# A change to a kernel

A Trainium2 kernel in raw Bass. Each change is traced through the code before it is run; then its result is given, and at the end why.

## The inputs

The reference program's inputs, by name, type and shape:

~~~text
x: float32 [128, 32, 256]
ctx_1024: float32 [128, 257, 256]
L0_xattn_Wq: float32 [256, 256]
L0_xattn_bq: float32 [256]
L0_xattn_Wk: float32 [256, 256]
L0_xattn_bk: float32 [256]
L0_xattn_Wv: float32 [256, 256]
L0_xattn_bv: float32 [256]
L0_xattn_Wo: float32 [256, 256]
L0_xattn_bo: float32 [256]
L0_attn_w_Q: float32 [256, 256]
L0_attn_w_K: float32 [256, 256]
L0_attn_w_V: float32 [256, 256]
L0_ffn_router_w: float32 [8, 256]
L0_ffn_w_gate: float32 [8, 512, 256]
L0_ffn_w_up: float32 [8, 512, 256]
L0_ffn_w_down: float32 [8, 256, 512]
L1_xattn_Wq: float32 [256, 256]
L1_xattn_Wo: float32 [256, 256]
L1_attn_W_qkv: float32 [256, 3072]
L1_attn_W_out: float32 [1024, 256]
L1_ffn_weight: float32 [256, 256]
~~~

## The kernel

This version passes the check below. Parts that the changes do not touch are left out, as marked.

~~~python
from contextlib import ExitStack
import numpy as np
import concourse.bass as bass
from concourse import mybir
F32 = mybir.dt.float32
F32R = mybir.dt.float32r
BF16 = mybir.dt.bfloat16
U32 = mybir.dt.uint32
ALU = mybir.AluOpType
ACT = mybir.ActivationFunctionType
AX_X = mybir.AxisListType.X
P = 128
B, T, D = 128, 32, 256
S = 257
S_EVEN = S + 1
KD = D // P
H = 16
BPG = P // T
G = B * T // P
GPS = 4
SB = -(-S // 32)
SP = SB * 32
SG = G // GPS
BPS = BPG * GPS
HPH = H // KD
XD = D // H
HG = 4
E, HID = 8, 512
KH = HID // P
D1 = 64
# ... lines 31 to 37 stand in the diff
CROSS = ("x0", "x1")
SELF = ("s0", "s1")
class Count:
    def __init__(self, nc, stack, name, events, by=1):
        self.sem, self.name, self.by = stack.enter_context(nc.semaphore(name)), name, by
        self.events = list(events)
        self.value = {e: by * (n + 1) for n, e in enumerate(self.events)}
        self.raised = 0
    def at(self, *event):
        assert self.events[self.raised] == event, (self.name, self.events[self.raised], event)
        self.raised += 1
        return self.sem, self.by
class Engine:
    def __init__(self, do):
        self.do, self.seen = do, {}
    def wait_ge(self, count, *event):
        value = count.value[event]
        if self.seen.get(count.name, 0) < value:
            self.do.wait_ge(count.sem, value)
            self.seen[count.name] = value
class Ring:
    def __init__(self, tiles):
        self.tiles, self.n, self.emptied, self.holds = tiles, 0, [None] * len(tiles), {}
    def take(self, what, count, *event):
        slot = self.n % len(self.tiles)
        self.n += 1
        before, self.emptied[slot] = self.emptied[slot], (count, *event)
        self.holds[what] = self.tiles[slot]
        return self.tiles[slot], before
    def __getitem__(self, what):
        return self.holds[what]
class Signals:
    def __init__(self, nc, stack):
        def count(name, events, by=1):
            return Count(nc, stack, name, events, by)
        def cross(*ranges, tags=CROSS):
            return grid(tags, *ranges)
# ... lines 75 to 82 left out
        pieces = [(tag, n, i) for tag, n in self.w_in if n != "o" for i in range(pieces_of(tag, n))]
# ... lines 84 to 91 left out
        self.pad, self.bq = count("pad", cross()), count("bq", [()])
        self.ctx_in = [count(f"ctx_in{i}", cross(g[i::2]), 16) for i in range(2)]
        self.ctx_hi, self.ctx_lo = count("ctx_hi", cross(b)), count("ctx_lo", cross(b))
        self.q_ps, self.q = count("q_ps", cross(s, k)), count("q", cross(s, k, range(2)))
        self.k_ps, self.k = count("k_ps", cross(b, k)), count("k", cross(b, k))
        self.k_placed = [count(f"k_placed{i}", grid(b[i::3], h, range(2)), 16) for i in range(3)]
        self.v_ps = count("v_ps", grid(b, range(2)))
# ... lines 99 to 106 stand in the diff
        self.s_v_ps, self.s_x0 = count("s_v_ps", grid(g)), count("s_x0", grid(g))
        half = range(F1 // 512)
        self.s_v = count("s_v", [("s0", n, 0) for n in g] + grid(("s1",), g, half))
        self.s_score, self.s_max, self.s_shift, self.s_exp, self.s_probT, self.s_sum, self.s_inv, self.s_pv, self.s_out = (
            count("s_" + n, grid(SELF, g)) for n in ("score", "max", "shift", "exp", "probT", "sum", "inv", "pv", "out"))
# ... lines 112 to 135 left out
def grid(*ranges):
    out = [()]
    for r in ranges:
        out = [(*head, x) for head in out for x in r]
# ... lines 140 to 145 stand in the diff
        (lh, ll), (rh, rl) = lhs(k), rhs(k)
        steps += [(lh, rh), (lh, rl), (ll, rh)]
    for n, (a, b) in enumerate(steps):
        last = pe.do.matmul(out, a, b, start=n == 0, stop=n == len(steps) - 1)
    return last
class Split:
    def __init__(self, nc, stack, name, shape):
        self.hi = stack.enter_context(nc.sbuf_tensor(name + "_hi", shape, F32R))
# ... lines 154 to 156 left out
class Weight(Split):
# ... lines 158 to 162 left out
        self.columns = int(np.prod(shape[1:])) // len(stages)
    def load(self, sp):
        for i, stage in enumerate(self.stages):
            sp.do.dma_start(stage[:, 0:self.columns], self.dram[:, i * self.columns:(i + 1) * self.columns]).then_inc(
                *self.s.w_in[self.tag, self.name].at(i))
    def split_hi(self, act):
        for i, stage in enumerate(self.stages):
            c = slice(i * self.columns, (i + 1) * self.columns)
            act.wait_ge(self.s.w_in[self.tag, self.name], len(self.stages) - 1)
            act.do.activation(self.hi[:, c], stage[:, 0:self.columns], ACT.Copy).then_inc(*self.s.w_hi.at(self.tag, self.name, i))
    def split_lo(self, dve):
        for i, stage in enumerate(self.stages):
# ... lines 175 to 177 left out
            dve.do.tensor_tensor(self.lo[:, c], stage[:, 0:self.columns], self.hi[:, c].bitcast(F32), ALU.subtract).then_inc(
# ... lines 179 to 183 left out
    def part(self, k, c0, c1):
        return self.pair(lambda t: t[:, k * self.width + c0:k * self.width + c1])
class LayerNorm:
    def __init__(self, nc, stack, s, tag, X, consts, dest):
        self.s, self.tag, self.X, self.consts, self.dest = s, tag, X, consts, dest
# ... lines 189 to 194 left out
    def take_stats(self, dve, i, j):
        s, tag = self.s, self.tag
        dve.do.bn_stats(self.stats[:, j, :], self.X[:, GPS * i + j, :]).then_inc(*s.ln_stats.at(tag, i, j))
        dve.wait_ge(s.ln_stats, tag, i, j)
        dve.do.bn_aggr(self.mv[:, j, :], self.stats[:, j, :]).then_inc(*s.ln_aggr.at(tag, i, j))
        if j == GPS - 1:
            dve.wait_ge(s.ln_aggr, tag, i, j)
            dve.do.tensor_scalar(self.var[:, :], self.mv[:, :, 1], LN_EPS, None, ALU.add).then_inc(*s.ln_var.at(tag, i))
# ... lines 203 to 214 left out
    def turn(self, pe, i, k, ring):
        bank, emptied = ring.take(("xT", i, k), self.s.xT_lo, self.tag, i, k)
# ... lines 217 to 222 left out
    def at(self, t, i, k):
        return t[:, k, :] if t.shape[2] == GPS * P else t[:, k, i * GPS * P:(i + 1) * GPS * P]
    def keep_hi(self, act, i, k, ring, dest=None):
        act.wait_ge(self.s.ln_T, self.tag, i, k)
        act.do.activation(self.at((dest or self.dest).hi, i, k), ring["xT", i, k][:, :], ACT.Copy).then_inc(
# ... lines 228 to 237 left out
class CrossAttention:
    def __init__(self, nc, stack, s, tag, X, ctx, consts, mats, biases, first):
        self.s, self.tag, self.X, self.ctx, self.consts, self.biases, self.first = s, tag, X, ctx, consts, biases, first
        def sb(name, shape, dt=F32):
            return stack.enter_context(nc.sbuf_tensor(f"{name}_{tag}", shape, dt))
        def split(name, shape):
            return Split(nc, stack, f"{name}_{tag}", shape)
        self.xT = split("xT", [P, KD, GPS * P])
        self.ln = LayerNorm(nc, stack, s, tag, X, consts, self.xT)
        self.q = [sb(f"q{i}", [P, KD, BPS, 2, T]) for i in range(2)]
# ... lines 248 to 273 stand in the diff
            self.w[n].load(sp)
        sp.do.dma_start(self.w_out[:, :, :], self.w_out_dram).then_inc(*s.w_in[tag, "o"].at(0))
        def load_ctx(g):
            if g >= 2:
# ... lines 278 to 283 stand in the diff
                sp.wait_ge(s.v, tag, b - 3, 1)
            for m in range(KD):
                for x in range(2):
                    i = 2 * m + x
                    for j in range(2):
                        sp.do.dma_start(self.kP[b % 3][i * T:(i + 1) * T, j, :],
                                        self.kT[b % 3][64 * j + x:64 * (j + 1):2, m, :]).then_inc(*s.k_placed[b % 3].at(b, i, j))
        load_ctx(0)
        load_ctx(1)
# ... lines 293 to 301 stand in the diff
        s, tag, w, banks = self.s, self.tag, self.w, self.banks
        def project_q(n, m):
            bank, emptied = banks.take(("q", n, m), s.q, tag, n, m, 1)
# ... lines 305 to 308 left out
            split_product(pe, bank[:, :], lambda k: w["q"].part(k, m * P, (m + 1) * P),
                          lambda k: self.xT.pair(lambda t: t[:, k, :]), KD).then_inc(*s.q_ps.at(tag, n, m))
        def project_k(b, m):
            bank, emptied = banks.take(("k", b, m), s.k, tag, b, m)
# ... lines 313 to 321 left out
        def project_v(b, j):
            bank, emptied = banks.take(("v", b, j), s.v, tag, b, j)
# ... lines 324 to 329 left out
            split_product(pe, bank[:, 0:SP], lambda k: w["v"].part(k, j * P, (j + 1) * P),
                          lambda k: self.ctxT[b % 3].pair(lambda t: t[:, k, :]), KD).then_inc(*s.v_ps.at(b, j))
        def scores(b):
            pe.wait_ge(s.k, tag, b, KD - 1)
            pe.wait_ge(s.q, tag, b // BPS, KD - 1, 1)
            if b:
                pe.wait_ge(s.exp, tag, b - 1, HG - 1)
# ... lines 337 to 369 stand in the diff
            project_q(0, m)
        for b in range(2):
            if not self.v_is_k:
                for half in range(2):
# ... lines 374 to 393 stand in the diff
                project_q(n, j - 8)
    def scalar(self, act):
        s, tag, banks = self.s, self.tag, self.banks
        def q(n, m):
            act.wait_ge(s.q_ps, tag, n, m)
            if n >= 2:
                act.wait_ge(s.score, tag, (n - 1) * BPS - 1)
            if self.biases:
                act.wait_ge(s.bq)
            for x in range(2):
                act.do.activation(self.q[n % 2][:, m, :, x, :], banks["q", n, m][:, :].rearrange("p (s q) -> p s q", q=T),
                                  ACT.Identity, bias=self.bq[:, m, x:x + 1] if self.biases else 0.0,
                                  scale=self.consts["pair_scale"][:, x:x + 1]).then_inc(*s.q.at(tag, n, m, x))
        def ctx_hi(b):
# ... lines 408 to 411 left out
            act.do.activation(self.ctxT[b % 3].hi[:, :, 0:S], self.ctx_in[g % 2][:, :, j, :], ACT.Copy).then_inc(
                *s.ctx_hi.at(tag, b))
        def k(b):
            n = SP if self.v_is_k else S
            if b >= 3:
                act.wait_ge(s.score, tag, b - 3)
                if self.v_is_k:
                    act.wait_ge(s.k_placed[b % 3], b - 3, HG - 1, 1)
            for m in range(KD):
                act.wait_ge(s.k_ps, tag, b, m)
                out, src = self.kT[b % 3][:, m, 0:n], banks["k", b, m][:, 0:n]
                if self.biases:
                    act.do.activation(out, src, ACT.Identity, bias=self.biases["k"][:, m:m + 1]).then_inc(*s.k.at(tag, b, m))
                else:
                    act.do.activation(out, src, ACT.Copy).then_inc(*s.k.at(tag, b, m))
        def exponentials(b):
            if b >= 2:
                act.wait_ge(s.inv, tag, b - 2)
            if b >= 3:
                act.wait_ge(s.prob_T, tag, b - 3)
            for r in range(HG):
# ... lines 433 to 438 stand in the diff
        for piece in range(KD):
            self.ln.keep_hi(act, 0, piece, banks)
        for b in range(3):
            ctx_hi(b)
        for m in range(KD):
# ... lines 444 to 451 stand in the diff
                exponentials(i)
            if i + 2 < B:
# ... lines 454 to 459 left out
    def vector(self, dve):
        s, tag, banks = self.s, self.tag, self.banks
        def find_max(b, half):
            dve.wait_ge(s.score, tag, b)
            if b >= 2:
                dve.wait_ge(s.exp, tag, b - 2, HG - 1)
            r = slice(2 * half, 2 * half + 2)
# ... lines 467 to 475 stand in the diff
            else:
                for j in range(2):
                    dve.wait_ge(s.v_ps, b, j)
                    dve.do.transpose(out[:, j], banks["v", b, j][:, 0:SP].rearrange("p (n t) -> p n t", t=T)).then_inc(
# ... lines 480 to 513 stand in the diff
            dve.do.memset(t.lo[:, :, S:SP].bitcast(F32), 0.0)
        for t in self.prob:
            ins = dve.do.memset(t[:, :, S:SP], 0.0)
        ins.then_inc(*s.pad.at(tag))
        if self.biases:
            for m in range(KD):
                ins = dve.do.tensor_scalar(self.bq[:, m, :], self.consts["pair_scale"][:, :], self.biases["q"][:, m:m + 1], None,
                                           ALU.mult)
# ... lines 522 to 528 left out
        for piece in range(KD):
            self.ln.keep_lo(dve, 0, piece, banks)
        dve.wait_ge(s.pad, tag)
# ... lines 532 to 548 stand in the diff
                normalise(i)
            if n < SG and j in (4, 5):
                dve.wait_ge(s.q_ps, tag, n - 1, KD - 1)
                self.ln.keep_lo(dve, n, j - 4, banks)
            if n < SG and j in (1, 2):
                dve.wait_ge(s.x_in[n])
                for half in range(GPS // 2):
                    self.ln.take_stats(dve, n, (j - 1) * (GPS // 2) + half)
            if n < SG and j == 3:
                self.ln.scale(dve, n)
    def gpsimd(self, pool):
# ... lines 560 to 567 left out
                                  self.ctxT[b % 3].hi[:, :, 0:S].bitcast(F32), ALU.subtract).then_inc(*s.ctx_lo.at(tag, b))
        def normalise(b):
            pool.wait_ge(s.inv, tag, b)
# ... lines 571 to 581 stand in the diff
            if n < SG and j == 2:
# ... lines 583 to 593 stand in the diff
        self.cells = cells
        self.column = {head(r, n): (r * self.NH + n) * T for r in range(R) for n in range(self.NH)}
class SelfSoftmax:
# ... lines 597 to 619 left out
    def softmax(self, dve, g):
        s, tag, t, e = self.s, self.tag, self.t, g % 2
        R, NH = self.order.R, self.order.NH
        src = self.score
# ... lines 624 to 628 left out
        if self.bound is not None:
# ... lines 630 to 634 left out
            src = self.cell(t["shifted"][e][:, :])
        dve.do.tensor_reduce(self.stat(t["neg_max"][e][:, :]), src, AX_X, ALU.max, negate=True).then_inc(*s.s_max.at(tag, g))
        dve.wait_ge(s.s_max, tag, g)
        dve.do.tensor_tensor(self.cell(t["shifted"][e][:, :]), src,
                             self.stat(t["neg_max"][e][:, :]).unsqueeze(3).to_broadcast([P, R, NH, T]), ALU.add).then_inc(
# ... lines 640 to 643 left out
        dve.do.transpose(t["probT"][e][:, :], t["prob"][e][:, :]).then_inc(*s.s_probT.at(tag, g))
        dve.do.tensor_reduce(t["sums"][e][:, :], t["prob"][e][:, :].rearrange("p (h q) -> p h q", q=T), AX_X, ALU.add).then_inc(
            *s.s_sum.at(tag, g))
        dve.wait_ge(s.s_sum, tag, g)
        own, sums = self.order.cells(t["inv"][e][:, :]), self.stat(t["sums"][e][:, :])
        if len(own.shape) == 4:
            sums = sums.rearrange("p r (m e) -> p r m e", m=own.shape[2])
        dve.do.reciprocal(own, sums).then_inc(*s.s_inv.at(tag, g))
    def weigh(self, pe, g, out, v, dv):
        s, tag, probT = self.s, self.tag, self.t["probT"][g % 2]
        pe.wait_ge(s.s_probT, tag, g)
        for h in range(H):
            c0 = self.order.column[h]
            for b in range(BPG):
                rows = slice(b * T, (b + 1) * T)
# ... lines 659 to 664 left out
class SelfAttention0:
    def __init__(self, nc, stack, s, X, consts, mats):
        self.s, self.X, self.consts = s, X, consts
        tag = self.tag = "s0"
        def sb(name, shape, dt=F32):
            return stack.enter_context(nc.sbuf_tensor(f"{name}_{tag}", shape, dt))
# ... lines 671 to 678 left out
        self.add = [sb(f"add{i}", [P, D]) for i in range(2)]
# ... lines 680 to 682 left out
        self.banks = Ring([stack.enter_context(nc.psum_tensor(f"ps_{i}_{tag}", [P, 512], F32)) for i in range(2)])
# ... lines 684 to 692 left out
    def tensor(self, pe):
        s, tag, banks, w = self.s, self.tag, self.banks, self.w
        def project(i, name, m):
            kept, done = (s.s_qT, s.s_qT_ps) if name == "q" else (s.s_kT, s.s_kT_ps)
            bank, emptied = banks.take((name, i, m), kept, i, m)
# ... lines 698 to 704 left out
        def project_v(g):
            i, j = g // GPS, g % GPS
            bank, emptied = banks.take(("v", g), s.s_v, tag, g, 0)
# ... lines 708 to 710 left out
            split_product(pe, bank[:, 0:D], lambda k: self.xT[i % 2].pair(lambda a: a[:, k, j * P:(j + 1) * P]),
                          lambda k: w["v"].part(k, 0, D), KD).then_inc(*s.s_v_ps.at(g))
        def q_k(g):
            q, k, c0 = self.qT[g // GPS % 2], self.kT[g // GPS % 2], g % GPS * P
            rows = lambda r: slice(r * T, (r + 1) * T)
# ... lines 716 to 742 left out
    def scalar(self, act):
        s, tag, banks = self.s, self.tag, self.banks
        def keep_qk(i, name, m):
# ... lines 746 to 749 left out
            if name == "q":
                act.do.activation(self.qT[i % 2][:, m, :], banks[name, i, m][:, :], ACT.Copy).then_inc(*kept.at(i, m))
# ... lines 752 to 769 left out
        for g in range(G + 1):
            i, j = g // GPS, g % GPS
            if g < G:
# ... lines 773 to 775 left out
                act.do.activation(self.v[g % 2][:, :], banks["v", g][:, 0:D], ACT.Copy).then_inc(*s.s_v.at(tag, g, 0))
# ... lines 777 to 784 left out
        s, tag, banks = self.s, self.tag, self.banks
# ... lines 786 to 833 left out
        self.s, self.mats = s, mats
        keep = lambda n, shape, dt=F32: stack.enter_context(nc.sbuf_tensor(f"{n}_moe", shape, dt))
        self.xT = Split(nc, stack, "xT_moe", [P, KD, B * T])
        self.share, self.logit, self.prob, self.hot = (keep(n, [P, G, E]) for n in ("share", "logit", "prob", "hot"))
# ... lines 838 to 860 left out
class Router:
    def __init__(self, nc, stack, s, X, consts, mats, tiles):
        self.s, self.consts, self.tiles = s, consts, tiles
        def sb(name, shape, dt=F32):
            return stack.enter_context(nc.sbuf_tensor(f"{name}_moe", shape, dt))
# ... lines 866 to 868 left out
        self.banks = Ring([stack.enter_context(nc.psum_tensor(f"ps_{i}_moe", [P, 512], F32)) for i in range(4)])
# ... lines 870 to 873 left out
    def tensor(self, pe):
        s, banks = self.s, self.banks
        def logits(i):
            bank, emptied = banks.take(("logitT", i), s.logitT, i)
# ... lines 878 to 884 left out
            bank, emptied = banks.take(("logit", i), s.logit, i)
# ... lines 886 to 899 left out
        s, banks = self.s, self.banks
# ... lines 901 to 936 left out
class Experts:
    def __init__(self, nc, stack, s, X, consts, tiles):
        self.s, self.X, self.consts, self.tiles = s, X, consts, tiles
        def sb(name, shape, dt=F32):
            return stack.enter_context(nc.sbuf_tensor(f"{name}_moe", shape, dt))
# ... lines 942 to 944 left out
        self.gate_banks, self.up_banks, self.y_banks = (
            [stack.enter_context(nc.psum_tensor(f"ps_{n}{i}_moe", [P, 512], F32)) for i in range(c)]
# ... lines 947 to 1077 left out
class BitLinear:
    def __init__(self, nc, stack, s, X, consts, weight, banks, out):
        self.s, self.X, self.consts, self.weight, self.banks, self.out = s, X, consts, weight, banks, out
        def sb(name, shape, dt=F32):
            return stack.enter_context(nc.sbuf_tensor(f"{name}_bit", shape, dt))
        self.w32 = sb("w32", [P, KD * D])
        self.row = sb("row", [P, 1])
# ... lines 1085 to 1096 left out
        bank, _ = self.banks.take("bit_w", self.s.bit_w, 1)
# ... lines 1098 to 1157 left out
    def turn(self, pe, g):
        bank, emptied = self.banks.take(("z", g), self.s.bit_zT, g)
# ... lines 1160 to 1171 left out
    def product(self, pe, g):
        bank, emptied = self.banks.take(("bit_y", g), self.s.bit_x, g)
# ... lines 1174 to 1181 left out
    def add(self, dve, g):
        dve.wait_ge(self.s.bit_y_ps, g)
        dve.wait_ge(self.s.bit_back, g // GPS)
        dve.do.scalar_tensor_tensor(out=self.X[:, g, :], in0=self.banks["bit_y", g][:, 0:D], scalar=self.back[:, g:g + 1],
                                    in1=self.X[:, g, :], op0=ALU.mult, op1=ALU.add).then_inc(*self.s.bit_x.at(g))
class SelfAttention1:
    def __init__(self, nc, stack, s, X, consts, mats, out):
        self.s, self.X, self.consts = s, X, consts
        tag = self.tag = "s1"
        def sb(name, shape, dt=F32):
            return stack.enter_context(nc.sbuf_tensor(f"{name}_{tag}", shape, dt))
# ... lines 1193 to 1201 left out
        self.attn = sb("attn", [P, F1])
# ... lines 1203 to 1207 left out
        self.banks = Ring([stack.enter_context(nc.psum_tensor(f"ps_{i}_{tag}", [P, 512], F32)) for i in range(4)])
# ... lines 1209 to 1212 left out
        flat = lambda a: a[:, :, :].rearrange("p a b -> p (a b)")
# ... lines 1214 to 1232 left out
    def tensor(self, pe):
        s, tag, banks, ident = self.s, self.tag, self.banks, self.consts["ident"]
        def project(g, i, c):
            n, j = g // GPS, g % GPS
            if i == 2:
                bank, emptied = banks.take(("qkv", g, i, c), s.s_v, tag, g, c)
            else:
                bank, emptied = banks.take(("qkv", g, i, c), s.r_swap, g, i, c)
# ... lines 1241 to 1244 left out
            split_product(pe, bank[:, :], lambda k: self.xT[n % 2].pair(lambda a: a[:, k, j * P:(j + 1) * P]),
                          lambda k: self.wqkv[i].part(k, c * 512, (c + 1) * 512), KD).then_inc(*s.r_qkv_ps.at(g, i, c))
        def turn(g, i, c):
            bank, emptied = banks.take(("rot", g, i, c), s.r_qkT, g, i, c)
            src = self.rot[self.turns(g, i, c)][:, :, :].rearrange("p h d -> p (h d)")
# ... lines 1250 to 1258 left out
        def turn_out(g, c):
            bank, emptied = banks.take(("attn", g, c), s.a_lo, g, c)
# ... lines 1261 to 1266 left out
        def project_out(g):
            bank, emptied = banks.take(("o", g), s.s_x1, g)
            pe.wait_ge(s.a_hi, g, self.NB - 1)
            pe.wait_ge(s.a_lo, g, self.NB - 1)
            if emptied:
                pe.wait_ge(*emptied)
            self.wout.await_split(pe)
            split_product(pe, bank[:, 0:D], lambda k: self.attnT.pair(lambda a: a[:, k * P:(k + 1) * P]),
                          lambda k: self.wout.part(k, 0, D), F1 // P).then_inc(*s.a_o_ps.at(g))
# ... lines 1276 to 1278 left out
        for g, now, before, out, n, j, done, jd, last in self.steps():
# ... lines 1280 to 1315 left out
    def scalar(self, act):
        s, tag, banks = self.s, self.tag, self.banks
# ... lines 1318 to 1322 left out
        def keep_v(g, c):
# ... lines 1324 to 1326 left out
            act.do.activation(self.v[g % 2][:, c * 512:(c + 1) * 512], banks["qkv", g, 2, c][:, :], ACT.Copy).then_inc(
                *s.s_v.at(tag, g, c))
        def keep_turned(g, i, c):
# ... lines 1330 to 1332 left out
            act.do.activation((self.qT, self.kT)[i][g % 2][:, 4 * c:4 * c + 4, :],
                              banks["rot", g, i, c][:, :].rearrange("p (n q) -> p n q", q=P), ACT.Copy).then_inc(*s.r_qkT.at(g, i, c))
        def attn_hi(g, c):
# ... lines 1336 to 1338 left out
            act.do.activation(self.attnT.hi[:, c * 512:(c + 1) * 512], banks["attn", g, c][:, :], ACT.Copy).then_inc(*s.a_hi.at(g, c))
# ... lines 1340 to 1343 left out
        for g, now, before, out, n, j, done, jd, last in self.steps():
# ... lines 1345 to 1362 left out
    def vector(self, dve):
        s, tag, banks = self.s, self.tag, self.banks
# ... lines 1365 to 1369 left out
        def rotate(g, i, c):
            e, old = self.turns(g, i, c), self.turn_before(g, i, c)
            b3 = banks["qkv", g, i, c][:, :].rearrange("p (h d) -> p h d", d=D1)
            cos = self.consts["cos"][:, :].unsqueeze(1).to_broadcast([P, self.HB, D1])
# ... lines 1374 to 1376 left out
            dve.do.tensor_tensor(self.turned[e][:, :, :], b3, cos, ALU.mult).then_inc(*s.r_turned.at(g, i, c))
            for a in range(2):
                sin = self.consts["sin"][:, a::2].unsqueeze(1).to_broadcast([P, self.HB, D1 // 2])
# ... lines 1380 to 1387 left out
            dve.do.tensor_tensor(self.attnT.lo[:, at], banks["attn", g, c][:, :], self.attnT.hi[:, at].bitcast(F32),
                                 ALU.subtract).then_inc(*s.a_lo.at(g, c))
# ... lines 1390 to 1397 left out
        for g, now, before, out, n, j, done, jd, last in self.steps():
# ... lines 1399 to 1410 left out
            if out:
                dve.wait_ge(s.a_o_ps, g - 2)
                dve.do.tensor_tensor(self.X[:, g - 2, :], self.X[:, g - 2, :], banks["o", g - 2][:, 0:D], ALU.add).then_inc(
# ... lines 1414 to 1428 left out
            if before:
# ... lines 1430 to 1433 left out
                dve.do.tensor_tensor(self.attn[:, :].rearrange("p (h d) -> p h d", d=D1), self.out,
                                     self.t["inv"][(g - 1) % 2][:, :].unsqueeze(2).to_broadcast([P, H, D1]), ALU.mult).then_inc(
# ... lines 1436 to 1438 left out
    def gpsimd(self, pool):
        s = self.s
        def rotate(g, i, c):
# ... lines 1442 to 1446 left out
            pool.do.tensor_tensor(self.rot[e][:, :, :], self.turned[e][:, :, :], self.swapped[e][:, :, :], ALU.add).then_inc(
                *s.r_rot.at(g, i, c))
        self.ln.root(pool, 0)
        for g, now, before, out, n, j, done, jd, last in self.steps():
# ... lines 1451 to 1458 left out
def build(nc, a, out):
    with ExitStack() as stack:
        def sb(name, shape):
            return stack.enter_context(nc.sbuf_tensor(name, shape, F32))
        s = Signals(nc, stack)
        X = sb("X", [P, G, D])
# ... lines 1465 to 1471 stand in the diff
        def load_constants(sp):
            load_x(sp, 0)
            sp.do.dma_start(table[:, :], a["tables"]).then_inc(*s.const_in.at("tables"))
            for n, t in biases.items():
                src = a["b_" + n]
                sp.do.dma_start(t[:, :], src.partition_broadcast(P) if n == "o" else src).then_inc(*s.const_in.at(n))
        def run(stage, first=None):
            with nc.Block() as block:
                @block.tensor
                def _(eng):
# ... lines 1482 to 1486 left out
                def _(eng):
# ... lines 1488 to 1491 left out
                if not isinstance(stage, Experts):
                    @block.gpsimd
                    def _(eng):
# ... lines 1495 to 1497 left out
                def _(eng):
# ... lines 1499 to 1501 left out
                def _(eng):
# ... lines 1503 to 1509 left out
        with ExitStack() as own:
            mats = {n: a["moe_" + n] for n in ("router", "gate", "up", "down")}
# ... lines 1512 to 1520 left out
def tables():
    rows = np.arange(P)
    position = rows % T
    freqs = 1.0 / 10000.0 ** (np.arange(0, D1, 2) / D1)
    angle = (np.arange(T)[:, None].astype(np.float32) * freqs[None, :].astype(np.float32))[position]
    sin = np.repeat(np.sin(angle), 2, axis=1)
    sin[:, 0::2] *= -1.0
    big = np.finfo(np.float32).max
# ... lines 1529 to 1535 stand in the diff
        "numbers": np.tile(np.arange(E), (P, 1)),
        "ones": np.ones((P, P)),
        "of_pair": rows[:, None] // XD % 2 == np.arange(2)[None, :],
        "minus_half": np.full((P, GPS), -0.5),
# ... lines 1540 to 1545 stand in the diff
    def columns(head, d):
        return (head * XD + d).reshape(-1)
# ... lines 1548 to 1570 stand in the diff
    }
    return {n: np.ascontiguousarray(t) for n, t in a.items()}
def kernel(**inputs):
    import concourse.bacc as _bacc
    from concourse.bass_utils import run_bass_kernel_spmd as _run
    nc = _bacc.Bacc("TRN2", target_bir_lowering=False, num_devices=1)
    arrays = {**lay_out({n: np.asarray(t) for n, t in inputs.items()}), **tables()}
    aps = {n: nc.dram_tensor(n, t.shape, F32, kind="ExternalInput").ap() for n, t in arrays.items()}
# ... lines 1579 to 1582 stand in the diff
~~~

## The check

Each version is built for the chip and then run in the instruction-level simulator with its race detector on. The run must end, and the outputs must be finite and agree with the reference within bounds. A version can fail by a data race, a semaphore race, a deadlock, NaN or inf, wrong values, a read of memory that it has not written, or a refusal by the build. The simulator fills memory that was never written with NaN and refuses most reads of bytes that still belong to an earlier tile.

## Change 1, to the kernel above

~~~diff
--- before.py
+++ after.py
@@ -31,7 +31,7 @@
 F1 = H * D1
 LN_EPS = 1e-5
 NEG_INF = -1e9
-TABLES = {"ident": P, "pair_scale": 2, "of_row": 2, "causal": T, "cos": D1, "sin": D1, "numbers": E, "ones": P,
+TABLES = {"ident": P, "pair_scale": 2, "causal": T, "cos": D1, "sin": D1, "numbers": E, "ones": P,
           "minus_half": GPS, "of_pair": T // XD}
 ROUND = 1.5 * 2.0 ** 23
 STAGES = ("x0", "s0", "moe", "x1", "s1")
@@ -99,8 +99,10 @@
         self.v = count("v", grid(("x0",), b, range(2)) + grid(("x1",), b, (1,)))
         self.score, self.neg_max, self.exp = count("score", cross(b)), count("neg_max", cross(b, range(2))), count("exp", cross(b, h))
         self.inv, self.prob, self.prob_T = (count(n, cross(b)) for n in ("inv", "prob", "prob_T"))
-        self.pv, self.attn = count("pv", cross(p)), count("attn", cross(p, range(2)))
-        self.o_ps, self.x_out = count("o_ps", cross(g)), count("x_out", cross(g))
+        self.v_zero, self.v_placed = count("v_zero", cross()), [count(f"v_placed{i}", cross(b[i::4], h), 16) for i in range(4)]
+        self.pv = count("pv", cross(b))
+        self.weighed, self.weighed_T, self.attn = (count(n, cross(p)) for n in ("weighed", "weighed_T", "attn"))
+        self.o_ps, self.x_out = count("o_ps", cross(range(G // 2))), count("x_out", cross(g))
         self.x_bias = count("x_bias", cross(g, tags=("x0",)))
         self.s_qT, self.s_kT = (count(f"s_{n}T", grid(s, k)) for n in "qk")
         self.s_qT_ps, self.s_kT_ps = (count(f"s_{n}T_ps", grid(s, k)) for n in "qk")
@@ -140,6 +142,8 @@
     return out
 def pieces_of(tag, name):
     return 2 if tag == "s1" else 1
+def slot(b):
+    return b % BPS // 8 * 8 + b % 2 * 4 + b % 8 // 2
 def split_product(pe, out, lhs, rhs, pieces):
     steps = []
     for k in range(pieces):
@@ -248,26 +252,25 @@
         self.ctx_in = [sb(f"ctx_in{i}", [P, KD, BPG, S]) for i in range(2)]
         self.ctxT = [split(f"ctxT{i}", [P, KD, SP]) for i in range(3)]
         self.kT = [sb(f"kT{i}", [P, KD, SP]) for i in range(3)]
-        self.v = [sb(f"v{i}", [P, SB, HG * XD]) for i in range(6)]
+        self.v = [sb(f"v{i}", [P, SB, HG * XD]) for i in range(3)]
+        self.v_wide = [sb(f"v_wide{i}", [P, HG, SB, HG * XD]) for i in range(4)]
         self.neg_max = [sb(f"neg_max{i}", [P, HG]) for i in range(2)]
         self.sums = [sb(f"sums{i}", [P, HG]) for i in range(2)]
         self.inv = [sb(f"inv{i}", [P, HG]) for i in range(2)]
         self.prob = [sb(f"prob{i}", [P, HG, SP]) for i in range(3)]
-        self.probT = [sb(f"probT{i}", [P, HG, SP]) for i in range(4)]
-        self.part = sb("part", [P, 2, 2 * T])
-        self.attn = [sb(f"attn{i}", [P, 2, P]) for i in range(2)]
+        self.probT = [sb(f"probT{i}", [P, HG, SP]) for i in range(3)]
+        self.weighed = [sb(f"weighed{i}", [P, P]) for i in range(2)]
+        self.attn = [sb(f"attn{i}", [P, HG, BPG, T]) for i in range(2)]
         self.v_is_k = "v" not in mats
         self.matrices = [n for n in "qkv" if n in mats]
         self.w = {n: Weight(nc, stack, s, tag, n, mats[n], [sb(f"w_in_{n}", [P, KD * D])]) for n in self.matrices}
         self.w.setdefault("k", self.w["q"])
-        self.w_out, self.w_out_dram = sb("w_o", [P, 2, D]), mats["o"]
+        self.w_out, self.w_out_dram = sb("w_o", [P, HG, D]), mats["o"]
         self.bq = sb("bq", [P, KD, 2]) if biases else None
         self.kP = [sb(f"kP{i}", [P, KD, SP]) for i in range(3)] if self.v_is_k else None
         self.ps = stack.enter_context(nc.psum_tensor(f"ps_score_{tag}", [P, HG, 512], F32))
-        self.banks = Ring([stack.enter_context(nc.psum_tensor(f"ps_{i}_{tag}", [P, 512], F32)) for i in range(2)])
-        self.ps_v = stack.enter_context(nc.psum_tensor(f"ps_v_{tag}", [P, 2, 512], F32))
-        self.weighed = self.ps_v[:, :, 0:4 * T].rearrange("p j (r c q) -> p j r c q", c=2, q=T)
-        self.ps_o = self.ps_v[:, 0, 512 - D:512]
+        self.banks = Ring([stack.enter_context(nc.psum_tensor(f"ps_{i}_{tag}", [P, 512], F32)) for i in range(3)])
+        self.ps_v = stack.enter_context(nc.psum_tensor(f"ps_v_{tag}", [P, 2, HG, XD], F32))
     def sync(self, sp):
         s, tag = self.s, self.tag
         for n in self.matrices:
@@ -278,6 +281,15 @@
                 sp.wait_ge(s.ctx_hi, tag, (g - 1) * BPG - 1)
                 sp.wait_ge(s.ctx_lo, tag, (g - 1) * BPG - 1)
             sp.do.dma_start(self.ctx_in[g % 2][:, :, :, :], self.ctx[g]).then_inc(*s.ctx_in[g % 2].at(tag, g))
+        def place_v(b):
+            sp.wait_ge(s.v, tag, b, 1)
+            if b >= 4:
+                sp.wait_ge(s.pv, tag, b - 4)
+            else:
+                sp.wait_ge(s.v_zero, tag)
+            for i in range(HG):
+                rows = slice(i * T, (i + 1) * T)
+                sp.do.dma_start(self.v_wide[b % 4][rows, i, :, :], self.v[b % 3][rows, :, :]).then_inc(*s.v_placed[b % 4].at(tag, b, i))
         def place_k(b):
             sp.wait_ge(s.k, tag, b, KD - 1)
             if b >= 3:
@@ -293,9 +305,13 @@
         if self.first:
             for i in range(1, SG):
                 self.first(sp, i)
+        if self.v_is_k:
+            place_k(0)
+            place_k(1)
         for i in range(B):
-            if self.v_is_k:
-                place_k(i)
+            place_v(i)
+            if self.v_is_k and i + 2 < B:
+                place_k(i + 2)
             if i % BPG == 1 and (i + 7) // BPG < G:
                 load_ctx((i + 7) // BPG)
     def tensor(self, pe):
@@ -337,33 +353,39 @@
             for r in range(HG):
                 rows = slice(r * T, (r + 1) * T)
                 for m in range(KD):
-                    q = self.q[b // BPS % 2][rows, m, b % BPS, :, :].rearrange("p x q -> p (x q)")
+                    q = self.q[b // BPS % 2][rows, m, slot(b), :, :].rearrange("p x q -> p (x q)")
                     ins = pe.do.matmul(self.ps[m * 2 * T:(m + 1) * 2 * T, r, 0:S], q, self.kT[b % 3][rows, m, 0:S],
                                        start=True, stop=True)
             ins.then_inc(*s.score.at(tag, b))
-        def weigh_v(p):
-            pe.wait_ge(s.v, tag, 2 * p + 1, 1)
-            pe.wait_ge(s.prob_T, tag, 2 * p + 1)
-            if p:
-                pe.wait_ge(s.attn, tag, p - 1, 1)
-            if p >= 2 and p % 2 == 0:
-                pe.wait_ge(s.x_out, tag, p // 2 - 1)
-            for c in range(2):
-                b = 2 * p + c
-                for n in range(SB):
-                    for j in range(2):
-                        for i in range(HG):
-                            rows, out = slice(i * T, (i + 1) * T), slice((i ^ j) * T, ((i ^ j) + 1) * T)
-                            ins = pe.do.matmul(self.weighed[out, j, :, c, :], self.v[b % 6][rows, n, j * T:(j + 1) * T],
-                                               self.probT[b % 4][rows, 2 * j:2 * j + 2, n * T:(n + 1) * T],
-                                               start=n == 0, stop=n == SB - 1)
-            ins.then_inc(*s.pv.at(tag, p))
-        def project_out(g):
-            pe.wait_ge(s.attn, tag, 2 * g + 1, 1)
+        def weigh_v(b):
+            pe.wait_ge(s.v_placed[b % 4], tag, b, HG - 1)
+            pe.wait_ge(s.prob_T, tag, b)
+            if b >= 2:
+                pe.wait_ge(s.weighed, tag, b // 2 - 1)
+            for n in range(SB):
+                for r in range(HG):
+                    ins = pe.do.matmul(self.ps_v[r * T:(r + 1) * T, b % 2, :, :], self.probT[b % 3][:, r, n * T:(n + 1) * T],
+                                       self.v_wide[b % 4][:, :, n, r * XD:(r + 1) * XD], start=n == 0, stop=n == SB - 1)
+            ins.then_inc(*s.pv.at(tag, b))
+        def turn_weighed(p):
+            bank, emptied = banks.take(("weighed", p), s.attn, tag, p)
+            pe.wait_ge(s.weighed, tag, p)
+            if emptied:
+                pe.wait_ge(*emptied)
+            pe.do.transpose(bank[:, 0:P], self.weighed[p % 2][:, :], self.consts["ident"][:, :]).then_inc(*s.weighed_T.at(tag, p))
+        def project_out(a):
+            out = [banks.take(("o", 2 * a + c), s.x_out, tag, 2 * a + c) for c in range(2)]
+            pe.wait_ge(s.attn, tag, 4 * a + 3)
             pe.wait_ge(s.w_in[tag, "o"], 0)
-            for j in range(2):
-                ins = pe.do.matmul(self.ps_o, self.attn[g % 2][:, j, :], self.w_out[:, j, :], start=j == 0, stop=j == 1)
-            ins.then_inc(*s.o_ps.at(tag, g))
+            for bank, emptied in out:
+                if emptied:
+                    pe.wait_ge(*emptied)
+            for r in range(HG):
+                for c, (bank, _) in enumerate(out):
+                    rows = slice(c * 2 * T, (c + 1) * 2 * T)
+                    ins = pe.do.matmul(bank[:, 0:D], self.attn[a % 2][rows, r, :, :].rearrange("p k q -> p (k q)"),
+                                       self.w_out[rows, r, :], start=r == 0, stop=r == HG - 1)
+            ins.then_inc(*s.o_ps.at(tag, a))
         for k in range(KD):
             self.ln.turn(pe, 0, k, banks)
         for m in range(KD):
@@ -374,20 +396,22 @@
                     project_v(b, half)
             for m in range(KD):
                 project_k(b, m)
-        for i in range(B + 4):
+        for i in range(B + 6):
             n, j = i // BPS + 1, i % BPS
             if i < B:
                 scores(i)
             if i + 2 < B and not self.v_is_k:
                 for half in range(2):
                     project_v(i + 2, half)
-            if i % 2 == 1 and 3 <= i < B + 3:
-                weigh_v((i - 3) // 2)
+            if 2 <= i < B + 2:
+                weigh_v(i - 2)
             if i + 2 < B:
                 for m in range(KD):
                     project_k(i + 2, m)
-            if i % 4 == 2 and i >= 6:
-                project_out((i - 6) // 4)
+            if i % 2 == 0 and 4 <= i < B + 4:
+                turn_weighed((i - 4) // 2)
+            if i % 8 == 3 and i >= 11:
+                project_out((i - 11) // 8)
             if n < SG and j in (4, 5):
                 self.ln.turn(pe, n, j - 4, banks)
             if n < SG and j in (8, 9):
@@ -433,6 +457,12 @@
                 act.wait_ge(s.neg_max, tag, b, r // 2)
                 act.do.activation(self.prob[b % 3][:, r, 0:S], self.ps[:, r, 0:S], ACT.Exp, bias=self.neg_max[b % 2][:, r:r + 1],
                                   accum_out=self.sums[b % 2][:, r:r + 1]).then_inc(*s.exp.at(tag, b, r))
+        def keep_weighed(p):
+            act.wait_ge(s.pv, tag, 2 * p + 1)
+            if p >= 2:
+                act.wait_ge(s.weighed_T, tag, p - 2)
+            act.do.activation(self.weighed[p % 2][:, :], self.ps_v[:, :, :, :].rearrange("p c i d -> p (c i d)"), ACT.Copy).then_inc(
+                *s.weighed.at(tag, p))
         act.wait_ge(s.const_in, "o")
         for n in self.matrices:
             self.w[n].split_hi(act)
@@ -444,8 +474,10 @@
             q(0, m)
         k(0)
         k(1)
-        for i in range(B + 4):
+        for i in range(B + 6):
             n, j = i // BPS + 1, i % BPS
+            if i % 2 == 0 and 4 <= i < B + 4:
+                keep_weighed((i - 4) // 2)
             if i + 3 < B:
                 ctx_hi(i + 3)
             if i < B:
@@ -467,9 +499,9 @@
             dve.do.tensor_reduce(self.neg_max[b % 2][:, r], self.ps[:, r, 0:S], AX_X, ALU.max, negate=True).then_inc(
                 *s.neg_max.at(tag, b, half))
         def turn_v(b):
-            if b >= 6:
-                dve.wait_ge(s.pv, tag, (b - 6) // 2)
-            out = self.v[b % 6][:, :, :].rearrange("p n (j d) -> p j n d", j=2)
+            if b >= 3:
+                dve.wait_ge(s.v_placed[(b - 3) % 4], tag, b - 3, HG - 1)
+            out = self.v[b % 3][:, :, :].rearrange("p n (j d) -> p j n d", j=2)
             if self.v_is_k:
                 dve.wait_ge(s.k_placed[b % 3], b, HG - 1, 1)
                 dve.do.transpose(out, self.kP[b % 3][:, :, :].rearrange("p j (n t) -> p j n t", t=T)).then_inc(*s.v.at(tag, b, 1))
@@ -480,34 +512,29 @@
                         *s.v.at(tag, b, j))
         def turn_prob(b):
             dve.wait_ge(s.prob, tag, b)
-            if b >= 4:
-                dve.wait_ge(s.pv, tag, (b - 4) // 2)
+            if b >= 3:
+                dve.wait_ge(s.pv, tag, b - 3)
             flat = lambda t: t[:, :, :].rearrange("p r t -> p (r t)")
-            dve.do.transpose(flat(self.probT[b % 4]), flat(self.prob[b % 3])).then_inc(*s.prob_T.at(tag, b))
+            dve.do.transpose(flat(self.probT[b % 3]), flat(self.prob[b % 3])).then_inc(*s.prob_T.at(tag, b))
         def normalise(b):
             dve.wait_ge(s.exp, tag, b, HG - 1)
             if b >= 2:
                 dve.wait_ge(s.prob, tag, b - 2)
             dve.do.reciprocal(self.inv[b % 2][:, :], self.sums[b % 2][:, :]).then_inc(*s.inv.at(tag, b))
-        def gather(p):
-            g, own = p // 2, self.consts["of_row"]
-            dve.wait_ge(s.pv, tag, p)
-            if g >= 2:
-                dve.wait_ge(s.o_ps, tag, g - 2)
-            by_head = self.ps_v[:, :, 0:4 * T].rearrange("p j (r q) -> p j r q", r=2)
+        def keep_attn(p):
+            a, k = p // 4, p % 4
+            dve.wait_ge(s.weighed_T, tag, p)
+            if a >= 2:
+                dve.wait_ge(s.o_ps, tag, a - 2)
+            out, src = self.attn[a % 2][:, :, k, :], banks["weighed", p][:, 0:P].rearrange("p (r q) -> p r q", q=T)
             if self.biases:
-                bias = self.biases["v"][:, :].unsqueeze(2).to_broadcast([P, 2, 2 * T])
-                dve.do.scalar_tensor_tensor(out=self.part[:, :, :], in0=by_head[:, :, 0], scalar=own[:, 0:1], in1=bias,
-                                            op0=ALU.mult, op1=ALU.add).then_inc(*s.attn.at(tag, p, 0))
+                dve.do.tensor_tensor(out, src, self.biases["v"][:, :].unsqueeze(2).to_broadcast([P, HG, T]), ALU.add).then_inc(
+                    *s.attn.at(tag, p))
             else:
-                dve.do.tensor_scalar(self.part[:, :, :], by_head[:, :, 0], own[:, 0:1], None, ALU.mult).then_inc(*s.attn.at(tag, p, 0))
-            dve.wait_ge(s.attn, tag, p, 0)
-            dve.do.scalar_tensor_tensor(out=self.attn[g % 2][:, :, p % 2 * 2 * T:(p % 2 + 1) * 2 * T], in0=by_head[:, :, 1],
-                                        scalar=own[:, 1:2], in1=self.part[:, :, :], op0=ALU.mult, op1=ALU.add).then_inc(
-                *s.attn.at(tag, p, 1))
+                dve.do.tensor_copy(out, src).then_inc(*s.attn.at(tag, p))
         def add_out(g):
-            dve.wait_ge(s.o_ps, tag, g)
-            dve.do.tensor_tensor(self.X[:, g, :], self.X[:, g, :], self.ps_o, ALU.add).then_inc(*s.x_out.at(tag, g))
+            dve.wait_ge(s.o_ps, tag, g // 2)
+            dve.do.tensor_tensor(self.X[:, g, :], self.X[:, g, :], banks["o", g][:, 0:D], ALU.add).then_inc(*s.x_out.at(tag, g))
         dve.wait_ge(s.const_in, "o")
         for t in self.ctxT:
             dve.do.memset(t.hi[:, :, S:SP].bitcast(F32), 0.0)
@@ -532,17 +559,18 @@
         lead = 0 if self.v_is_k else 2
         for b in range(lead):
             turn_v(b)
-        for i in range(B + 4):
+        for i in range(B + 6):
             n, j = i // BPS + 1, i % BPS
             if i < B:
                 find_max(i, 0)
                 find_max(i, 1)
-            if i % 4 == 3 and i >= 7:
-                add_out((i - 7) // 4)
+            if i % 8 == 4 and i >= 12:
+                add_out((i - 12) // 4)
+                add_out((i - 12) // 4 + 1)
+            if i % 2 == 1 and 5 <= i < B + 5:
+                keep_attn((i - 5) // 2)
             if i + lead < B:
                 turn_v(i + lead)
-            if i % 2 == 0 and 4 <= i < B + 4:
-                gather((i - 4) // 2)
             if 1 <= i <= B:
                 turn_prob(i - 1)
             if i < B:
@@ -571,11 +599,14 @@
             t = self.prob[b % 3][:, :, 0:S]
             pool.do.tensor_tensor(t, t, self.inv[b % 2][:, :].unsqueeze(2).to_broadcast([P, HG, S]), ALU.mult).then_inc(
                 *s.prob.at(tag, b))
+        for t in self.v_wide:
+            ins = pool.do.memset(t[:, :, :, :], 0.0)
+        ins.then_inc(*s.v_zero.at(tag))
         pool.wait_ge(s.const_in, "o")
         self.ln.root(pool, 0)
         for b in range(3):
             ctx_lo(b)
-        for i in range(B + 4):
+        for i in range(B + 6):
             n, j = i // BPS + 1, i % BPS
             if i + 3 < B:
                 ctx_lo(i + 3)
@@ -583,11 +614,11 @@
                 self.ln.root(pool, n)
             if i < B:
                 normalise(i)
-            if self.biases and i % 4 == 3 and i >= 7:
-                g = (i - 7) // 4
-                pool.wait_ge(s.x_out, tag, g)
-                pool.do.tensor_tensor(self.X[:, g, :], self.X[:, g, :], self.biases["o"][:, :], ALU.add).then_inc(
-                    *s.x_bias.at(tag, g))
+            if self.biases and i % 8 == 4 and i >= 12:
+                for g in ((i - 12) // 4, (i - 12) // 4 + 1):
+                    pool.wait_ge(s.x_out, tag, g)
+                    pool.do.tensor_tensor(self.X[:, g, :], self.X[:, g, :], self.biases["o"][:, :], ALU.add).then_inc(
+                        *s.x_bias.at(tag, g))
 class HeadOrder:
     def __init__(self, R, head, cells):
         self.R, self.NH = R, H // R
@@ -1465,7 +1496,7 @@
         table = sb("constants", list(a["tables"].shape))
         starts = np.cumsum([0, *TABLES.values()])
         consts = {n: table[:, c:c + w] for (n, w), c in zip(TABLES.items(), starts.tolist())}
-        biases = {n: sb("bias_" + n, [P, w]) for n, w in (("q", KD), ("k", KD), ("v", 2), ("o", D))}
+        biases = {n: sb("bias_" + n, [P, w]) for n, w in (("q", KD), ("k", KD), ("v", HG), ("o", D))}
         pe, dve, act, pool, sp = Engine(nc.tensor), Engine(nc.vector), Engine(nc.scalar), Engine(nc.gpsimd), Engine(nc.sync)
         def load_x(sp, i):
             sp.do.dma_start(X[:, i * GPS:(i + 1) * GPS, :], a["x"][:, i * GPS:(i + 1) * GPS, :]).then_inc(*s.x_in[i].at())
@@ -1529,7 +1560,6 @@
     out = {
         "ident": np.eye(P),
         "pair_scale": (rows[:, None] % 2 == np.arange(2)[None, :]) * XD ** -0.5,
-        "of_row": rows[:, None] % T // XD == np.arange(2)[None, :],
         "causal": np.where(position[:, None] >= np.arange(T)[None, :], big, NEG_INF),
         "cos": np.repeat(np.cos(angle), 2, axis=1),
         "sin": sin,
@@ -1540,6 +1570,7 @@
     }
     assert {n: t.shape[1] for n, t in out.items()} == TABLES
     return {"tables": np.concatenate([out[n] for n in TABLES], axis=1).astype(np.float32)}
+BATCHES = np.arange(B).reshape(B // 8, 4, 2).transpose(0, 2, 1).reshape(-1)
 def lay_out(i):
     def pieces(m):
         return m.reshape(m.shape[0] // P, P, m.shape[1]).transpose(1, 0, 2)
@@ -1548,23 +1579,23 @@
     piece, row = np.arange(KD)[:, None], np.arange(P)[None, :]
     qk = columns(8 * piece + 2 * (row // T) + row % 2, row % T // 2)
     v = columns(8 * (row // 64) + 2 * (2 * piece + row % T // XD) + row // T % 2, row % XD)
-    half, row = np.arange(2)[None, :], np.arange(P)[:, None]
-    group = row // T ^ half
-    o = columns(8 * (group // 2) + 2 * (2 * half + row % T // XD) + group % 2, row % XD)
+    r, row = np.arange(HG)[None, :], np.arange(P)[:, None]
+    group = row % 64 // XD
+    o = columns(8 * (group // 2) + 2 * r + group % 2, row % XD)
     a = {
-        "x": i["x"].reshape(G, P, D).transpose(1, 0, 2),
+        "x": i["x"][BATCHES].reshape(G, P, D).transpose(1, 0, 2),
         "ctx": i["ctx_1024"].transpose(0, 2, 1).reshape(G, BPG, KD, P, S).transpose(0, 3, 2, 1, 4),
         "x0_q": pieces(i["L0_xattn_Wq"].T[:, qk]), "x0_k": pieces(i["L0_xattn_Wk"].T[:, qk]),
-        "x0_v": pieces(i["L0_xattn_Wv"].T[:, v]), "x0_o": i["L0_xattn_Wo"].T[o].reshape(P, 2, D),
+        "x0_v": pieces(i["L0_xattn_Wv"].T[:, v]), "x0_o": i["L0_xattn_Wo"].T[o].reshape(P, HG, D),
         "b_q": i["L0_xattn_bq"][qk].reshape(KD, P).T, "b_k": i["L0_xattn_bk"][qk].reshape(KD, P).T,
-        "b_v": i["L0_xattn_bv"][o].reshape(P, 2), "b_o": i["L0_xattn_bo"],
+        "b_v": i["L0_xattn_bv"][o].reshape(P, HG), "b_o": i["L0_xattn_bo"],
         "s0_q": pieces(i["L0_attn_w_Q"]), "s0_k": pieces(i["L0_attn_w_K"]),
         "s0_v": pieces(i["L0_attn_w_V"]),
         "moe_router": pieces(i["L0_ffn_router_w"].T),
         "moe_gate": np.stack([pieces(m.T) for m in i["L0_ffn_w_gate"]]),
         "moe_up": np.stack([pieces(m.T) for m in i["L0_ffn_w_up"]]),
         "moe_down": np.stack([pieces(m.T) for m in i["L0_ffn_w_down"]]),
-        "x1_q": pieces(i["L1_xattn_Wq"].T[:, qk]), "x1_o": i["L1_xattn_Wo"].T[o].reshape(P, 2, D),
+        "x1_q": pieces(i["L1_xattn_Wq"].T[:, qk]), "x1_o": i["L1_xattn_Wo"].T[o].reshape(P, HG, D),
         "s1_qkv": np.stack([pieces(m) for m in np.split(i["L1_attn_W_qkv"], 3, axis=1)]),
         "s1_out": pieces(i["L1_attn_W_out"]),
         "bit_weight": pieces(i["L1_ffn_weight"].T),
@@ -1579,4 +1610,5 @@
     out = nc.dram_tensor("out", (P, G, D), F32, kind="ExternalOutput").ap()
     build(nc, aps, out)
     r = _run(nc, [arrays], core_ids=[0])
-    return r.results[0]["out"].transpose(1, 0, 2).reshape(B, T, D)
+    rows = r.results[0]["out"].transpose(1, 0, 2).reshape(B, T, D)
+    return rows[np.argsort(BATCHES)]
~~~

### Trace

1. Inventory, in diff order.
- TABLES loses `of_row`.
- Counts: new `v_zero`, `v_placed0..3`, `weighed`, `weighed_T`. `pv` is per batch, `attn` per pair, `o_ps` per two groups.
- `slot(b)` is added.
- Buffers: `v` 6→3, `v_wide` x4, `probT` 4→3, `weighed` x2, larger `attn` and `w_out`. PSUM ring 2→3, `ps_v` is [P,2,4,16].
- SP: `place_v`, and `place_k` moved two ahead.
- PE: `slot`, new `weigh_v`, `turn_weighed`, `project_out`, loop B+6.
- ACT: `keep_weighed`.
- DVE: `turn_v`, `turn_prob`, `keep_attn`, `add_out`.
- Pool: zeroing of `v_wide`, bias timing.
- Host: `BATCHES`, `o`, `b_v`, output unpermuted.

2. Space. PSUM: `ps` 4 banks, ring 3, `ps_v` 2·4·16·4 = 512 B at offset 14336, inside bank 7. SBUF, x1 as the larger: X 32768, table 432·4 = 1728, biases 1056, xT 8192, q 16384, ctx_in 16448, ctxT 13824, kT 6912, kP 6912, v 6912, v_wide 4·9216 = 36864, prob and probT 27648, weighed 1024, attn 4096, two weights 12288, w_out 4096. The sum is 197152 B against about 212992. LayerNorm's tiles are left out; 15.8 KB remain for them.

3. Does the wide product select the right heads? `scores` puts head 8m+2r+x on rows i=2m+x of column r. The 32×32 block transpose gives probT[(i,s), r, n·32+q]. `v` holds at row (i,s), chunk n, column r·16+d the same head, from the host `v` map (r = 2·piece + row%32//16). `v_wide[rows, i, :, :]` is nonzero only for its own i, so out[r·32+q, b%2, i, d] is one head. Shapes: stationary [128,32], moving [128,4,16], out [32,4,16]. Keys past 257 have zero probability through the `prob` memset. The product is right.

4. Has_written bits: b=1, n=0 has `start` and clears the whole bank in quadrant r, b=0's columns too. b=0's nine steps have already been issued, and the Trainium skill's PSUM page says only bits are cleared, not data, and matmuls complete in order. The four groups that are open together lie in four different quadrants. No sum is lost.

5. Transposed side. `weighed` is [(r,q),(c,i,d)]; the transpose gives [(c,i,d),(r,q)], stored as attn[(c,i,d), r, k, q] with k=p%4. `project_out(a)` takes rows c·64..c·64+63, K=64, M=128, N=256, giving rows k·32+q for batch 8a+2k+c. Weight rows: group=row%64//16=i, head 8(i//2)+2r+i%2, which matches. The bias is [P,4] with the same index. The two row tiles write two different ring banks, so they do not share a bank.

6. Batch order. `BATCHES` at (a,c,k) is 8a+2k+c, so X group 2a+c matches. For b=13: slot = 8+4+2 = 14; in BATCHES, batch 13 has a=1,c=1,k=2, position 14. `b // BPS` stays the same chunk. The output is restored by `argsort`; the context remains in true b order, as do kT and v. Attention within a batch uses 32-row blocks, which the permutation keeps whole.

7. `v_wide` writes and reads. The pool memsets end with `v_zero`; each core runs its own partitions in sequence, so the last memset's completion covers the earlier ones. SP waits `v_zero` for b<4, and PE waits `v_placed` of all four DMAs. At b=4, SP waits pv(0), so PE has finished buffer 0. Zeros off the diagonal are never overwritten, since the same rows/i slices recur. `v[b%3]`: `turn_v(3)` waits v_placed[0] at 64, the full count. Could DMAs of b=4 fill that count early? `place_v(4)` needs v(4), which DVE produces after `turn_v(3)`, and also pv(0). They cannot.

8. `probT[b%3]`: `turn_prob(3)` waits pv(0). Per-batch `pv` events are raised 0..127 in order. `ps_v`: `weigh_v(2)` and `weigh_v(3)` wait weighed(0); ACT reads after pv(1). So ACT and PE never share bank 7 at once. `weighed[p%2]`: ACT waits weighed_T(p-2). `attn[a%2]`: DVE waits o_ps(a-2).

9. Deadlock, first trips. At PE i=4, `weigh_v(2)` needs weighed(0), the head of ACT iteration 4; that needs pv(1), issued at PE i=3. Then `turn_weighed(0)` reuses in x0 the bank of v(6,1), emptied by DVE `turn_v(6)` in iteration 4. That needs v_placed(3), hence v(3) and `v_zero`, both available. At i=5, x0's third take, k(7,0), needs attn(0), from `keep_attn` before `turn_v(7)` in DVE iteration 5; its input was issued at PE i=4.

10. Middle: PE i=11, `project_out(0)` needs attn(3) from DVE i=11, itself from weighed_T(3) at PE i=10. Its banks held v(13,1) and k(13,0), emptied in iteration 11. At i=12, v(14,1) reuses o0's bank and needs x_out(0); DVE does `add_out` after find_max(12), and score(12) was issued first. In x1, k(14,1) and `turn_weighed(4)` reuse o0 and o1, both emptied by the same pair. At j=4 an extra `ln.turn` take makes x0's v1 at i+1 wait on attn, which DVE does before its own `turn_v`. No cycle appears.

11. SP in x1: k(0) and k(1) are placed ahead. `place_v(i)` needs v(i), from DVE iteration i after place_k(i), sent at SP i-2. `place_k(i+2)` needs k(i+2), whose `project_k` follows `weigh_v(i-2)`, which needs v_placed(i-2): earlier in SP order. load_ctx at i=1 waits ctx_hi(3) and ctx_lo(3), both from iteration 0. Nothing closes a loop. The omitted lines for q and k on ACT are not judged.

12. Last trips: weigh_v(127) at i=129, turn_weighed(63) and keep_weighed(63) at 130, keep_attn(63) and project_out(15) at 131, add_out(30),(31) and the biases at 132. The loop ends at 133. Event order asserts hold: `o_ps` 0..15, `x_out` 0..31.

13. Operands: `keep_attn` has one PSUM input on DVE, with output [P,4,32]. Pool touches only SBUF. The ACT copy reads a contiguous [P,128]. LayerNorm reads chunk n of X at i=16(n-1)+1 and following, before add_out changes groups 4n and up from i=16n+12.

14. Weighing: no fault found. The riskiest access is the DMA into `v_wide` against PE's reads, closed by `sp.wait_ge(s.pv, tag, b - 4)` and `pe.wait_ge(s.v_placed[b % 4], tag, b, HG - 1)`. Residual risk lies in LayerNorm's unseen space, the total of semaphores and the unseen ACT lines. The forecast is a pass.

Verdict before the run: it passes the check (chance of passing: 88 in 100).

### Result

The version passed the check. It also gave the right result on a Trainium2 chip.

## Why change 1 passed

A near version deadlocked:

~~~text
DeadlockException: Deadlock detected!
simulate(): machine quiescent with 25 timeline(s) still parked — deadlock:
  core 0 I-10535: parked on SemWait { wait: SyncWait { sync_type: semaphore, id: 147, ant_name: Some("v"), wait_mode: sem_ge_imm, wait_value: Some(16), wait_reg: None }, receive_overhead_ns: 0 }
  core 0 I-11393: parked on SemWait { wait: SyncWait { sync_type: semaphore, id: 151, ant_name: Some("inv"), wait_mode: sem_ge_imm, wait_value: Some(6), wait_reg: None }, receive_overhead_ns: 35 }
[cut]
~~~

From that version to this one:

~~~diff
--- before.py
+++ after.py
@@ -565,6 +565,4 @@
                 find_max(i, 0)
                 find_max(i, 1)
-            if i + lead < B:
-                turn_v(i + lead)
             if i % 8 == 4 and i >= 12:
                 add_out((i - 12) // 4)
@@ -572,4 +570,6 @@
             if i % 2 == 1 and 5 <= i < B + 5:
                 keep_attn((i - 5) // 2)
+            if i + lead < B:
+                turn_v(i + lead)
             if 1 <= i <= B:
                 turn_prob(i - 1)
~~~

The tightest place is the PSUM ring of three banks shared by PE, ACT and DVE in x0. At PE i=4 the takes run v(6,0), v(6,1), k(6,0), k(6,1), weighed(0), then xT(1,0) from `self.ln.turn`, since n=1 and j=4. At i=5, v(7,0) gets the bank of k(6,1), and v(7,1) gets the bank of weighed(0). `banks.take(("weighed", p), s.attn, tag, p)` makes that take wait for attn(0).

In the passing version DVE iteration 5 runs `keep_attn((i - 5) // 2)` before `turn_v(i + lead)`, so attn(0) is raised before DVE waits for v_ps(7,1).

The near version has `turn_v(i + lead)` first: DVE waits for v_ps(7,1), PE waits for attn(0), and attn(0) stands behind the DVE wait. The message agrees. `v` at 16 is v(7,1), for which `place_v(7)` waits. `inv` at 6 is inv(5), which DVE raises later in iteration 5; the waiter is likely Pool's `normalise(5)`. The PE and DVE waits are not in the uncut lines. The same cycle stands at i=12, where v(14,1) needs x_out(0) and `add_out` came after `turn_v`; not run, as the machine stopped earlier.

The deciding rule comes from the code: bank reuse waits combined with each engine's program order.

The trace in hindsight. The forecast was right. Step 10 decided it: the extra `ln.turn` take makes v(7,1) wait on attn, "which DVE does before its own `turn_v`". Step 9 is false in "x0's third take, k(7,0), needs attn(0)": it is the second take, v(7,1), while k(7,0) gets the bank of xT(1,0). Step 10 mends this only in general form. Step 2 is false in "two weights 12288": x1 loads only q, so 6144 B, and its sum is 191008 B. "x1 as the larger" is false too: x0, with three weights, no kP and a 16 B `bq`, reaches 196400 B. Step 2 names only LayerNorm's tiles as left out, but its list also omits `neg_max`, `sums` and `inv`, 96 B in either stage, which these sums omit too. Steps 2 and 11 rested on left-out lines for LayerNorm's space and ACT; the pass settles that space, semaphores and those waits sufficed in this run.

To carry over. When a change adds takes to a shared PSUM ring, list the takes in order, including occasional ones such as `ln.turn`. For each reused bank, check that the engine that empties it does so before that engine waits for the product going into it.
